# A change to a kernel

A Trainium2 kernel in raw Bass. Each change is traced through the code before it is run; then its result is given, and at the end why.

## The reference

~~~python
import numpy as np
import jax
import jax.numpy as jnp
def _softmax(x, axis=-1):
    return jax.nn.softmax(x, axis=axis)
def _gelu(x):
    return jax.nn.gelu(x, approximate=True)
def _silu(x):
    return jax.nn.silu(x)
def _sigmoid(x):
    return jax.nn.sigmoid(x)
def _layernorm(x, axis=-1, eps=1e-05):
    m = jnp.mean(x, axis=axis, keepdims=True)
    v = jnp.var(x, axis=axis, keepdims=True)
    return (x - m) / jnp.sqrt(v + eps)
def _scatter_add(tgt, idx, src, axis=0):
    return tgt.at[idx].add(src)
def _segment_sum(src, seg, n):
    return jax.ops.segment_sum(src, seg, n)
kernel_name = 'mk_cond_resid_d1_seqx_r2_a8e0ed'
def setup_inputs(seed: int=0):
    np.random.seed(seed)
    _w = jnp.asarray
    def _rec_inputs():
        import jax
        import jax.numpy as jnp
        _rk = jax.random.key(seed)
        x = -0.0001546 + 1 * jax.random.normal(jax.random.fold_in(_rk, 1), (8, 512, 512), jnp.float32)
        _lenS = 512 - jax.random.randint(jax.random.fold_in(_rk, 7), (8,), 0, max(1, 512 // 4) + 1, jnp.int32)
        _lenS2 = 512 - jax.random.randint(jax.random.fold_in(_rk, 8), (8,), 0, max(1, 512 // 4) + 1, jnp.int32)
        itok_B_1_98 = jax.random.randint(jax.random.fold_in(_rk, 11), (8,), 1, 99, jnp.int32)
        return (x, itok_B_1_98)
    x, itok_B_1_98 = _rec_inputs()
    def _L0_cond_setup():
        import jax, jax.numpy as jnp
        import numpy as np
        B = 128
        D = 512
        K = 100
        key = jax.random.key(seed)
        kx, kt, ks = jax.random.split(key, 3)
        x = jax.random.normal(kx, (B, D, D), dtype=jnp.float32)
        T = jax.random.normal(kt, (K, D, D), dtype=jnp.float32)
        fwd_steps = jax.random.randint(ks, (B,), 1, K + 1, dtype=jnp.int64)
        return {'x': x, 'fwd_steps': fwd_steps, 'T': T}
    _L0_cond_all = _L0_cond_setup()
    _L0_cond_in = {k: v for k, v in _L0_cond_all.items() if k in ('T',)}
    del _L0_cond_all
    return {'x': x, 'itok_B_1_98': itok_B_1_98, 'L0_cond_T': _L0_cond_in['T']}
def reference(x, itok_B_1_98, L0_cond_T):
    import jax
    import jax.numpy as jnp
    def _L0_cond_ref(x, fwd_steps, T):
        import jax, jax.numpy as jnp
        import numpy as np
        B = 128
        D = 512
        K = 100
        Tb = T[fwd_steps - 1]
        return jnp.einsum('bij,bjk->bik', Tb, x)
    x = x + _L0_cond_ref(x, itok_B_1_98, L0_cond_T)
    return x
_drawn_inputs = setup_inputs
def setup_inputs(seed=0):
    import zlib
    import numpy as np
    out = dict(_drawn_inputs(seed))
    spreads = {}
    factors = {}
    for name, (base, spread) in spreads.items():
        noise = np.random.default_rng([zlib.crc32(name.encode()), seed]).standard_normal(out[name].shape)
        drawn = base * np.exp(spread * noise) if base else spread * noise
        out[name] = jnp.asarray(drawn.astype(out[name].dtype))
    for name, factor in factors.items():
        out[name] = (out[name] * factor).astype(out[name].dtype)
    return out
~~~

## The kernel

This version passes the check below.

~~~python
import concourse.bass as bass
from concourse import mybir
from contextlib import ExitStack
def cond_resid(nc, x, itok, T, out):
    fp32 = mybir.dt.float32
    fp32r = mybir.dt.float32r
    ALU = mybir.AluOpType
    COPY = mybir.ActivationFunctionType.Copy
    B, D, _ = x.shape
    K = T.shape[0]
    P = 128
    N = D // P
    Q = 32
    G = P // Q
    UNITS = B * N
    PAIRS = UNITS // 2
    X_SLOTS, T_SLOTS, X_SETS, T_SETS, OUT_SLOTS = 4, 3, 3, 4, 2
    RADIX = 4096.0
    LEAN = 1.0 - 0.5 / RADIX
    BY_PE = [N, N - 1] + [1] * (B - 2)
    FIRST_X = [(0, 1), (1, 2), (2, 4)]
    WARM, REWARM = 4, 4
    HALVES = [slice(0, D // 2), slice(D // 2, D)]
    x_part = x.rearrange("b (p u) k -> b p u k", u=N)
    out_part = out.rearrange("b (p u) k -> b p u k", u=N)
    T_rows = T.rearrange("t (p n) j -> t p n j", n=N)
    T_part = T.rearrange("t (m q n) (g c) -> t n g q m c", n=N, q=Q, g=G)
    itok_row = itok.rearrange("(a b) -> a b", a=1)
    ctx = ExitStack()
    with ctx:
        sb = lambda name, shape, dt: ctx.enter_context(nc.sbuf_tensor(name, shape, dt))
        ps = lambda name, shape: ctx.enter_context(nc.psum_tensor(name, shape, fp32))
        sem = lambda name: ctx.enter_context(nc.semaphore(name))
        x_sb = [sb(f"x_sb{s}", [P, N, D], fp32) for s in range(X_SLOTS)]
        T_sb = [sb(f"T_sb{s}", [P, N, D], fp32) for s in range(T_SLOTS)]
        xH = [sb(f"xH{s}", [P, N, D], fp32r) for s in range(X_SETS)]
        xL = [sb(f"xL{s}", [P, N, D], fp32r) for s in range(X_SETS)]
        xD = [sb(f"xD{s}", [P, N, D], fp32r) for s in range(X_SETS)]
        TH_r = [sb(f"TH_r{s}", [P, 2, N, P], fp32r) for s in range(T_SETS)]
        TL = [sb(f"TL{s}", [P, 2, N, P], fp32r) for s in range(T_SETS)]
        TD_r = [sb(f"TD_r{s}", [P, 2, N, P], fp32r) for s in range(T_SETS)]
        out_sb = [sb(f"out_sb{s}", [P, N, D], fp32) for s in range(OUT_SLOTS)]
        eye = sb("eye", [P, P], fp32)
        itok_sb = sb("itok_sb", [1, B], itok.dtype)
        turned = ps("turned", [P, 2, N, P])
        xH_copy = ps("xH_copy", [P, 2, D])
        same = [ps(f"same{i}", [P, D]) for i in range(2)]
        diff = [ps(f"diff{i}", [P, D]) for i in range(2)]
        last_diff = [diff[(UNITS - 1) % 2], same[UNITS % 2]]
        eye_step = sem("eye_step")
        itok_loaded = sem("itok_loaded")
        x_loaded = [sem(f"x_loaded{s}") for s in range(X_SLOTS)]
        first_x_loaded = [sem(f"first_x_loaded{i}") for i in range(len(FIRST_X))]
        T_loaded = [[sem(f"T_loaded{s}_{n}") for n in range(N)] for s in range(T_SLOTS)]
        turned_by_pe = sem("turned_by_pe")
        turned_by_dve = sem("turned_by_dve")
        TH_ready = sem("TH_ready")
        TL_ready = sem("TL_ready")
        TD_ready = sem("TD_ready")
        xH_ready = sem("xH_ready")
        xH_copied = sem("xH_copied")
        first_xL_ready = sem("first_xL_ready")
        xL_ready = sem("xL_ready")
        xD_ready = sem("xD_ready")
        same_ready = sem("same_ready")
        seeded = sem("seeded")
        diff_ready = sem("diff_ready")
        last_diff_ready = sem("last_diff_ready")
        sum_ready = sem("sum_ready")
        stored = [sem(f"stored{s}") for s in range(OUT_SLOTS)]
        last_stored = sem("last_stored")
        block = ctx.enter_context(nc.Block())
        def single_units(k):
            return [2, 3] if k == 0 else []
        def T_pairs(k):
            return [p for p in {0: [], 1: [2, 3]}.get(k, [k + 2]) if p < PAIRS]
        def x_halves(k):
            return [h for h in [k + 2] if h < 2 * B]
        def xD_halves(k):
            return [h for h in [k + 1] if 2 <= h < 2 * B]
        def by_pe(U):
            return U % N < BY_PE[U // N]
        def turns_by_pe(U):
            return sum(by_pe(V) for V in range(U))
        def turns_by_dve(U):
            return U - turns_by_pe(U)
        def wait_turned(eng, U):
            eng.wait_ge(turned_by_pe, turns_by_pe(U))
            if turns_by_dve(U):
                eng.wait_ge(turned_by_dve, turns_by_dve(U))
        def T_transfers(b):
            if b == 0:
                return {0: (1, 1), 1: (2, 1), 2: (N, 1)}
            pe = BY_PE[b]
            return {n: (min(n + 2, pe), 1) for n in range(0, pe, 2)} | {n: (n + 1, G) for n in range(pe, N)}
        def wait_T_loaded(eng, U):
            b, n = U // N, U % N
            s = b % T_SLOTS
            first = max(f for f in T_transfers(b) if f <= n)
            count = sum(T_transfers(c)[first][1] for c in range(s, b + 1, T_SLOTS) if first in T_transfers(c))
            eng.wait_ge(T_loaded[s][first], 16 * count)
        def half(tiles, h):
            return tiles[h // 2 % X_SETS][:, 2 * (h % 2):2 * (h % 2) + 2]
        def load_x(eng, b, tiles=slice(0, N)):
            eng.dma_start(x_sb[b % X_SLOTS][:, tiles], x_part[b, :, tiles]).then_inc(x_loaded[b % X_SLOTS], 16)
        def load_T(eng, t, b):
            s = b % T_SLOTS
            for n, (end, pieces) in T_transfers(b).items():
                if pieces == 1:
                    eng.dma_start(T_sb[s][:, n:end], T_rows[bass.ds(t, 1), :, n:end].rearrange("a p n j -> (a p) n j")
                                  ).then_inc(T_loaded[s][n], 16)
                    continue
                for g in range(G):
                    eng.dma_start(T_sb[s][g * Q:(g + 1) * Q, n].rearrange("q (m c) -> q m c", m=G),
                                  T_part[bass.ds(t, 1), n, g].rearrange("a q m c -> (a q) m c")
                                  ).then_inc(T_loaded[s][n], 16)
        def store(eng, b, tiles, done, cols=slice(0, D)):
            eng.dma_start(out_part[b, :, tiles, cols], out_sb[b % OUT_SLOTS][:, tiles, cols]).then_inc(done, 16)
        @block.sync
        def _(sp):
            def matrix(entry):
                t = sp.value_load(entry) - 1
                t = t + (t < 0) * K
                t = t * (t > 0)
                t = t + (t > K - 1) * (K - 1 - t)
                return sp.snap(t, min_val=0, max_val=K - 1)
            t = matrix(itok_row[0:1, 0:1])
            load_T(sp, t, 0)
            load_x(sp, 1)
            sp.wait_ge(itok_loaded, 16)
            for b in range(1, T_SLOTS):
                load_T(sp, matrix(itok_sb[0:1, b:b + 1]), b)
            for b in range(B - 1):
                if b + T_SLOTS < B:
                    t = matrix(itok_sb[0:1, b + T_SLOTS:b + T_SLOTS + 1])
                    wait_turned(sp, (b + 1) * N)
                    load_T(sp, t, b + T_SLOTS)
                for n in (2, N):
                    sp.wait_ge(sum_ready, b * N + n)
                    store(sp, b, slice(n - 2, n), stored[b % OUT_SLOTS])
            sp.wait_ge(sum_ready, UNITS - 1)
            store(sp, B - 1, slice(N - 2, N - 1), last_stored)
            sp.wait_ge(sum_ready, UNITS + 1)
            store(sp, B - 1, slice(N - 1, N), last_stored, HALVES[1])
            sp.wait_ge(last_stored, 16 * 4)
            for s in range(OUT_SLOTS):
                sp.wait_ge(stored[s], 32 * ((B - 2 - s) // OUT_SLOTS + 1))
        @block.scalar
        def _(act):
            def cut_first_x(u):
                act.wait_ge(first_x_loaded[min(u, 2)], 16)
                nc.scalar.activation(xH[0][:, u], x_sb[0][:, u], COPY, scale=LEAN).then_inc(xH_ready, 1)
            def cut_x_half(h):
                b = h // 2
                act.wait_ge(x_loaded[b % X_SLOTS], 16 * ((b - 1) // X_SLOTS + 1))
                if b >= X_SETS:
                    act.wait_ge(same_ready, (b - X_SETS + 1) * N)
                i = 2 * (h % 2)
                nc.scalar.activation(half(xH, h), x_sb[b % X_SLOTS][:, i:i + 2], COPY, scale=LEAN).then_inc(xH_ready, 2)
            def copy_xH_half(h):
                act.wait_ge(xH_ready, 2 * h + 2)
                if h:
                    act.wait_ge(xD_ready, 2 * h)
                nc.scalar.activation(xH_copy[:], half(xH, h).bitcast(fp32), COPY).then_inc(xH_copied, 2)
            def cut_T(U):
                wait_turned(act, U + 1)
                if U >= 2:
                    act.wait_ge(TL_ready, U - 1)
                nc.scalar.activation(TH_r[U // 2][:, U % 2], turned[:, U % 2], COPY, scale=LEAN / RADIX).then_inc(TH_ready, 1)
            def cut_T_pair(p):
                wait_turned(act, 2 * p + 2)
                if p >= T_SETS:
                    act.wait_ge(same_ready, 2 * (p - T_SETS) + 2)
                    act.wait_ge(TD_ready, 2 * (p - T_SETS) + 2)
                nc.scalar.activation(TH_r[p % T_SETS][:], turned[:], COPY, scale=LEAN / RADIX).then_inc(TH_ready, 2)
            def seed(U):
                act.wait_ge(same_ready, U + 1)
                if U >= 2:
                    act.wait_ge(sum_ready, U - 1)
                if U < UNITS - 1:
                    nc.scalar.activation(diff[U % 2][:], same[U % 2][:], COPY, scale=-(RADIX + 1.0)).then_inc(seeded, 1)
                    return
                act.wait_ge(seeded, U)
                for bank, cols in zip(last_diff, HALVES):
                    nc.scalar.activation(bank[:, cols], same[U % 2][:, cols], COPY, scale=-(RADIX + 1.0)).then_inc(seeded, 1)
            for done, (u, end) in zip(first_x_loaded, FIRST_X):
                act.dma_start(x_sb[0][:, u:end], x_part[0, :, u:end]).then_inc(done, 16)
            act.dma_start(itok_sb[:], itok_row).then_inc(itok_loaded, 16)
            for u in range(N):
                cut_first_x(u)
            cut_T(0)
            copy_xH_half(0)
            cut_T(1)
            copy_xH_half(1)
            for k in range(PAIRS):
                b = k // 2
                seed(2 * k)
                for U in single_units(k)[:1]:
                    cut_T(U)
                x_first = k % 2 or k == 2
                if x_first:
                    for h in x_halves(k):
                        cut_x_half(h)
                for p in T_pairs(k)[:1]:
                    cut_T_pair(p)
                if not x_first:
                    for h in x_halves(k):
                        cut_x_half(h)
                if k % 2 == 0 and k and b + 2 < B:
                    if b >= 2:
                        act.wait_ge(sum_ready, (b - 1) * N)
                    load_x(act, b + 2)
                seed(2 * k + 1)
                for U in single_units(k)[1:]:
                    cut_T(U)
                for h in x_halves(k):
                    copy_xH_half(h)
                for p in T_pairs(k)[1:]:
                    cut_T_pair(p)
                if k == 0:
                    load_x(act, 2)
            act.wait_ge(sum_ready, (B - 1) * N + 2)
            store(act, B - 1, slice(0, 2), last_stored)
            act.wait_ge(sum_ready, UNITS)
            store(act, B - 1, slice(N - 1, N), last_stored, HALVES[0])
        @block.gpsimd
        def _(pool):
            nc.gpsimd.memset(eye[:], 0.0).then_inc(eye_step, 1)
            pool.wait_ge(eye_step, 1)
            nc.gpsimd.affine_select(out=eye[:], in_=eye[:], compare_op=ALU.not_equal, fill=1.0,
                                    base=0, pattern=[[-1, P]], channel_multiplier=1).then_inc(eye_step, 1)
            def cut_x_half(h):
                b, i = h // 2, 2 * (h % 2)
                pool.wait_ge(xH_ready, 2 * h + 2)
                nc.gpsimd.tensor_tensor(half(xL, h), x_sb[b % X_SLOTS][:, i:i + 2], half(xH, h).bitcast(fp32),
                                        ALU.subtract).then_inc(xL_ready, 2)
            def cut_T(U):
                pool.wait_ge(TL_ready, U + 1)
                nc.gpsimd.tensor_tensor(TD_r[U // 2][:, U % 2], TH_r[U // 2][:, U % 2].bitcast(fp32),
                                        TL[U // 2][:, U % 2].bitcast(fp32), ALU.subtract).then_inc(TD_ready, 1)
            def cut_T_pair(p):
                s = p % T_SETS
                pool.wait_ge(TL_ready, 2 * p + 2)
                if p >= T_SETS:
                    pool.wait_ge(diff_ready, 2 * (p - T_SETS) + 2)
                nc.gpsimd.tensor_tensor(TD_r[s][:], TH_r[s][:].bitcast(fp32), TL[s][:].bitcast(fp32), ALU.subtract
                                        ).then_inc(TD_ready, 2)
            cut_T(0)
            cut_T(1)
            for k in range(PAIRS):
                for U in single_units(k)[:1]:
                    cut_T(U)
                for h in x_halves(k):
                    cut_x_half(h)
                for U in single_units(k)[1:]:
                    cut_T(U)
                for p in T_pairs(k):
                    cut_T_pair(p)
        @block.vector
        def _(dve):
            def first_xL(u):
                dve.wait_ge(xH_ready, u + 1)
                nc.vector.tensor_tensor(xL[0][:, u], x_sb[0][:, u], xH[0][:, u].bitcast(fp32), ALU.subtract
                                        ).then_inc(first_xL_ready, 1)
            def cut_x_half(h):
                if h < 2:
                    dve.wait_ge(first_xL_ready, 2 * h + 2)
                else:
                    dve.wait_ge(xL_ready, 2 * h - N + 2)
                dve.wait_ge(xH_copied, 2 * h + 2)
                if h // 2 >= X_SETS:
                    dve.wait_ge(diff_ready, (h // 2 - X_SETS + 1) * N)
                nc.vector.scalar_tensor_tensor(half(xD, h), half(xL, h).bitcast(fp32), -RADIX, xH_copy[:],
                                               ALU.mult, ALU.add).then_inc(xD_ready, 2)
            def turn(U):
                b, n = U // N, U % N
                wait_T_loaded(dve, U)
                dve.wait_ge(TL_ready, U - 1)
                nc.vector.transpose(turned[:, U % 2].rearrange("p u (m q) -> p m u q", q=Q),
                                    T_sb[b % T_SLOTS][:, n].rearrange("p (m c u) -> p m u c", c=Q, u=N)
                                    ).then_inc(turned_by_dve, 1)
            def turn_pair(p):
                for U in (2 * p, 2 * p + 1):
                    if not by_pe(U):
                        turn(U)
            def cut_T(U):
                dve.wait_ge(TH_ready, U + 1)
                nc.vector.scalar_tensor_tensor(TL[U // 2][:, U % 2], TH_r[U // 2][:, U % 2].bitcast(fp32), -RADIX,
                                               turned[:, U % 2], ALU.mult, ALU.add).then_inc(TL_ready, 1)
            def cut_T_pair(p):
                s = p % T_SETS
                dve.wait_ge(TH_ready, 2 * p + 2)
                nc.vector.scalar_tensor_tensor(TL[s][:], TH_r[s][:].bitcast(fp32), -RADIX, turned[:],
                                               ALU.mult, ALU.add).then_inc(TL_ready, 2)
            def sum_up(U):
                b, n = U // N, U % N
                dve.wait_ge(diff_ready, U + 1)
                if n == 0 and b >= OUT_SLOTS:
                    dve.wait_ge(stored[b % OUT_SLOTS], 32 * (b // OUT_SLOTS))
                nc.vector.tensor_tensor(out_sb[b % OUT_SLOTS][:, n], x_sb[b % X_SLOTS][:, n], diff[U % 2][:],
                                        ALU.subtract).then_inc(sum_ready, 1)
            for u in range(N):
                first_xL(u)
            cut_T(0)
            cut_x_half(0)
            cut_T(1)
            cut_x_half(1)
            for k in range(PAIRS):
                for p in T_pairs(k)[:1]:
                    turn_pair(p)
                for h in xD_halves(k):
                    cut_x_half(h)
                if k:
                    sum_up(2 * k - 1)
                for U in single_units(k):
                    cut_T(U)
                for p in T_pairs(k)[:1]:
                    cut_T_pair(p)
                for p in T_pairs(k)[1:]:
                    turn_pair(p)
                sum_up(2 * k)
                for p in T_pairs(k)[1:]:
                    cut_T_pair(p)
            for i, cols in enumerate(HALVES):
                dve.wait_ge(last_diff_ready, i + 1)
                nc.vector.tensor_tensor(out_sb[(B - 1) % OUT_SLOTS][:, N - 1, cols], x_sb[(B - 1) % X_SLOTS][:, N - 1, cols],
                                        last_diff[i][:, cols], ALU.subtract).then_inc(sum_ready, 1)
        @block.tensor
        def _(pe):
            def warm_up():
                for i in range(2):
                    for j in range(N):
                        nc.tensor.matmul(diff[i][:, j * P:(j + 1) * P], eye[:], eye[:], start=(j == 0), stop=(j == N - 1))
                rewarm(WARM)
            def rewarm(times):
                for _ in range(times):
                    nc.tensor.matmul(same[1][:, 0:P], eye[:], eye[:], start=True, stop=True)
            def turn(U):
                s, n = U // N % T_SLOTS, U % N
                wait_T_loaded(pe, U)
                if U >= 2:
                    pe.wait_ge(TL_ready, U - 1)
                rows = T_sb[s][:, n].rearrange("p (c j) -> p j c", j=N)
                for j in range(N):
                    done = nc.tensor.transpose(turned[:, U % 2, j], rows[:, j], eye[:])
                done.then_inc(turned_by_pe, 1)
            def turn_pair(p):
                for U in (2 * p, 2 * p + 1):
                    if by_pe(U):
                        turn(U)
            def multiply_high(U):
                b, n = U // N, U % N
                p, i, s = U // 2 % T_SETS, U % 2, b % X_SETS
                if U >= 2:
                    pe.wait_ge(seeded, U - 1)
                pe.wait_ge(TH_ready, U + 1)
                for j in range(N):
                    if n == 0:
                        pe.wait_ge(xH_ready, b * N + j + 1)
                    nc.tensor.matmul(same[U % 2][:], TH_r[p][:, i, j], xH[s][:, j], start=(j == 0), stop=False)
            def multiply_low(U):
                b, n = U // N, U % N
                p, i, s = U // 2 % T_SETS, U % 2, b % X_SETS
                pe.wait_ge(TL_ready, U + 1)
                for j in range(N):
                    if n == 0 and b == 0:
                        pe.wait_ge(first_xL_ready, j + 1)
                    elif n == 0:
                        pe.wait_ge(xL_ready, (b - 1) * N + j + 1)
                    done = nc.tensor.matmul(same[U % 2][:], TL[p][:, i, j], xL[s][:, j], start=False, stop=(j == N - 1))
                done.then_inc(same_ready, 1)
            def multiply_diff(U):
                b, n = U // N, U % N
                p, i, s = U // 2 % T_SETS, U % 2, b % X_SETS
                pe.wait_ge(seeded, U + 1)
                pe.wait_ge(TD_ready, U + 1)
                for j in range(N):
                    if n == 0:
                        pe.wait_ge(xD_ready, b * N + j + 1)
                    done = nc.tensor.matmul(diff[U % 2][:], TD_r[p][:, i, j], xD[s][:, j], start=False,
                                            stop=(j == N - 1), skip_group_check=True)
                done.then_inc(diff_ready, 1)
            def multiply_last_diff(U):
                p, i, s = U // 2 % T_SETS, U % 2, U // N % X_SETS
                pe.wait_ge(seeded, U + 2)
                pe.wait_ge(TD_ready, U + 1)
                for bank, cols in zip(last_diff, HALVES):
                    for j in range(N):
                        done = nc.tensor.matmul(bank[:, cols], TD_r[p][:, i, j], xD[s][:, j, cols], start=False,
                                                stop=(j == N - 1), skip_group_check=True)
                    done.then_inc(last_diff_ready, 1)
            pe.wait_ge(eye_step, 2)
            warm_up()
            turn(0)
            rewarm(REWARM)
            for k in range(PAIRS):
                multiply_high(2 * k)
                if k == 0:
                    turn(1)
                multiply_low(2 * k)
                for U in single_units(k)[:1]:
                    turn(U)
                for p in T_pairs(k)[:1]:
                    if k != 2:
                        turn_pair(p)
                if k:
                    multiply_diff(2 * k - 1)
                if k == 2:
                    turn_pair(T_pairs(k)[0])
                multiply_high(2 * k + 1)
                multiply_low(2 * k + 1)
                for U in single_units(k)[1:]:
                    turn(U)
                multiply_diff(2 * k)
                for p in T_pairs(k)[1:]:
                    turn_pair(p)
            multiply_last_diff(UNITS - 1)
def kernel(x, itok_B_1_98, L0_cond_T):
    import numpy as np
    import concourse.bacc as bacc
    from concourse.bass_utils import run_bass_kernel_spmd
    nc = bacc.Bacc("TRN2", target_bir_lowering=False, num_devices=1)
    arrays, args = {}, []
    for name, a in (("x", x), ("itok", itok_B_1_98), ("T", L0_cond_T)):
        arrays[name] = np.ascontiguousarray(a)
        args.append(nc.dram_tensor(name, arrays[name].shape, mybir.dt.from_np(arrays[name].dtype),
                                   kind="ExternalInput").ap())
    out = nc.dram_tensor("out", arrays["x"].shape, mybir.dt.float32, kind="ExternalOutput").ap()
    cond_resid(nc, *args, out)
    return run_bass_kernel_spmd(nc, [arrays], core_ids=[0]).results[0]["out"]
~~~

## The check

Each version is built for the chip and then run in the instruction-level simulator with its race detector on. The run must end, and the outputs must be finite and agree with the reference within bounds. A version can fail by a data race, a semaphore race, a deadlock, NaN or inf, wrong values, a read of memory that it has not written, or a refusal by the build. The simulator fills memory that was never written with NaN and refuses most reads of bytes that still belong to an earlier tile. The race detector takes semaphore waits and drains, with what follows from them, as order. Queue order serves between TensorE's matmuls and transposes, except in the row-tile case below; on another engine it does not order a compute instruction's write after an earlier compute instruction's read, whatever the distance. It also counts as data races, when nothing orders them, two engines on one PSUM bank and 32-partition quadrant, reads included; two matmuls from different row tiles of one tiling mode into one bank and quadrant; and two Pool instructions in which different Q7 cores both read or both write the same 16 partitions, the cores being counted from each operand's start partition. A wait on an engine's compute instruction covers its earlier compute instructions. Most reads of SBUF or PSUM bytes last written under another tensor's name are refused, padding included.

## Change 1, to the kernel above

~~~diff
--- before.py
+++ after.py
@@ -17,9 +17,10 @@
     X_SLOTS, T_SLOTS, X_SETS, T_SETS, OUT_SLOTS = 4, 3, 3, 4, 2
     RADIX = 4096.0
     LEAN = 1.0 - 0.5 / RADIX
-    BY_PE = [N, N - 1] + [1] * (B - 2)
+    BY_PE = [N, N - 1] + [0] * (B - 2)
+    FLAT_SLOTS = 2
     FIRST_X = [(0, 1), (1, 2), (2, 4)]
-    WARM, REWARM = 4, 4
+    WARM, REWARM = 7, 3
     HALVES = [slice(0, D // 2), slice(D // 2, D)]
     x_part = x.rearrange("b (p u) k -> b p u k", u=N)
     out_part = out.rearrange("b (p u) k -> b p u k", u=N)
@@ -42,6 +43,7 @@
         out_sb = [sb(f"out_sb{s}", [P, N, D], fp32) for s in range(OUT_SLOTS)]
         eye = sb("eye", [P, P], fp32)
         itok_sb = sb("itok_sb", [1, B], itok.dtype)
+        T_flat = [sb(f"T_flat{s}", [P, D], fp32) for s in range(FLAT_SLOTS)]
         turned = ps("turned", [P, 2, N, P])
         xH_copy = ps("xH_copy", [P, 2, D])
         same = [ps(f"same{i}", [P, D]) for i in range(2)]
@@ -52,6 +54,7 @@
         x_loaded = [sem(f"x_loaded{s}") for s in range(X_SLOTS)]
         first_x_loaded = [sem(f"first_x_loaded{i}") for i in range(len(FIRST_X))]
         T_loaded = [[sem(f"T_loaded{s}_{n}") for n in range(N)] for s in range(T_SLOTS)]
+        flattened = sem("flattened")
         turned_by_pe = sem("turned_by_pe")
         turned_by_dve = sem("turned_by_dve")
         TH_ready = sem("TH_ready")
@@ -80,6 +83,9 @@
             return [h for h in [k + 1] if 2 <= h < 2 * B]
         def by_pe(U):
             return U % N < BY_PE[U // N]
+        flat_pairs = list(range(2 * len([n for n in BY_PE if n]), PAIRS))
+        def flattens(k):
+            return [p for p in {1: [4], 2: [5, 6]}.get(k, [k + 4]) if p in flat_pairs]
         def turns_by_pe(U):
             return sum(by_pe(V) for V in range(U))
         def turns_by_dve(U):
@@ -162,6 +168,14 @@
                 if h:
                     act.wait_ge(xD_ready, 2 * h)
                 nc.scalar.activation(xH_copy[:], half(xH, h).bitcast(fp32), COPY).then_inc(xH_copied, 2)
+            def flatten(p):
+                U, i = 2 * p + 1, flat_pairs.index(p)
+                wait_T_loaded(act, U)
+                if i >= FLAT_SLOTS:
+                    act.wait_ge(turned_by_dve, turns_by_dve(2 * flat_pairs[i - FLAT_SLOTS] + 2))
+                nc.scalar.activation(T_flat[i % FLAT_SLOTS].rearrange("p (m u c) -> p m u c", m=G, u=N),
+                                     T_sb[U // N % T_SLOTS][:, U % N].rearrange("p (m c u) -> p m u c", c=Q, u=N), COPY
+                                     ).then_inc(flattened, 1)
             def cut_T(U):
                 wait_turned(act, U + 1)
                 if U >= 2:
@@ -197,15 +211,10 @@
                 seed(2 * k)
                 for U in single_units(k)[:1]:
                     cut_T(U)
-                x_first = k % 2 or k == 2
-                if x_first:
-                    for h in x_halves(k):
-                        cut_x_half(h)
+                for h in x_halves(k):
+                    cut_x_half(h)
                 for p in T_pairs(k)[:1]:
                     cut_T_pair(p)
-                if not x_first:
-                    for h in x_halves(k):
-                        cut_x_half(h)
                 if k % 2 == 0 and k and b + 2 < B:
                     if b >= 2:
                         act.wait_ge(sum_ready, (b - 1) * N)
@@ -219,6 +228,8 @@
                     cut_T_pair(p)
                 if k == 0:
                     load_x(act, 2)
+                for p in flattens(k):
+                    flatten(p)
             act.wait_ge(sum_ready, (B - 1) * N + 2)
             store(act, B - 1, slice(0, 2), last_stored)
             act.wait_ge(sum_ready, UNITS)
@@ -274,10 +285,15 @@
                                                ALU.mult, ALU.add).then_inc(xD_ready, 2)
             def turn(U):
                 b, n = U // N, U % N
-                wait_T_loaded(dve, U)
+                if U % 2 and U // 2 in flat_pairs:
+                    i = flat_pairs.index(U // 2)
+                    dve.wait_ge(flattened, i + 1)
+                    rows = T_flat[i % FLAT_SLOTS].rearrange("p (m u c) -> p m u c", m=G, u=N)
+                else:
+                    wait_T_loaded(dve, U)
+                    rows = T_sb[b % T_SLOTS][:, n].rearrange("p (m c u) -> p m u c", c=Q, u=N)
                 dve.wait_ge(TL_ready, U - 1)
-                nc.vector.transpose(turned[:, U % 2].rearrange("p u (m q) -> p m u q", q=Q),
-                                    T_sb[b % T_SLOTS][:, n].rearrange("p (m c u) -> p m u c", c=Q, u=N)
+                nc.vector.transpose(turned[:, U % 2].rearrange("p u (m q) -> p m u q", q=Q), rows
                                     ).then_inc(turned_by_dve, 1)
             def turn_pair(p):
                 for U in (2 * p, 2 * p + 1):
~~~

### Trace

1. Hunks in order.
- `BY_PE` becomes `[4, 3, 0, 0, 0, 0, 0, 0]`; `FLAT_SLOTS = 2`; `WARM, REWARM = 7, 3`. This touches `T_transfers`, `by_pe`, the turn counts, and bank `same[1]`.
- New SBUF buffers `T_flat[0..1]`, [128, 512] fp32, 2 KiB per partition each.
- New semaphore `flattened`.
- New `flat_pairs` and `flattens(k)`.
- New ScalarE `flatten(p)`: reads `T_sb`, writes `T_flat`, increments `flattened` by 1.
- The `x_first` branches go; `cut_x_half` always precedes `cut_T_pair`.
- `flatten` is called at the end of each ScalarE trip.
- VectorE `turn(U)` takes odd units of flat pairs from `T_flat` after waiting on `flattened`.

2. Sizes: B = 8, N = 4, UNITS = 32, PAIRS = 16. `T_transfers(b)` for b >= 2 has pe = 0, so it is `{n: (n+1, 4)}` for n = 0..3. Does `wait_T_loaded` count right? Slot 0 holds b = 0, 3, 6. At b = 3, n = 0: 1 + 4 pieces, so 80. At n = 3, key 3 is absent for b = 0, so 64. Slot 1 holds b = 1, 4, 7. At b = 4, n = 1: key 1 is absent from `T_transfers(1)`, so 64, which matches the four DMAs into `T_loaded[1][1]`. The waits always ask for the full total. This closes.

3. Turn counts. PE turns U = 0..6 (7 turns), VectorE turns U = 7..31. `wait_turned(10)` asks PE 7 and VectorE 3 (U = 7, 8, 9). Does reloading `T_sb` wait for the new ScalarE reader? SP does `wait_turned(sp, (b + 1) * N)`. An odd unit's `turn` follows a wait on `flattened`, so this depends on that wait meaning the right flatten. Left to step 6.

4. `T_flat` layout. ScalarE writes the view `p (m u c) -> p m u c`, offset 128m + 32u + c, from `T_sb` column 128m + 4c + u. VectorE reads the same `T_flat` view, so blocks and order equal those of the direct read. Both operands are fp32 in SBUF with three free dims, and the copy has scale 1. Space: 192 KiB of large tiles plus `eye` and `itok_sb`, then 4 KiB more: about 196.5 KiB against the ≈208 KiB usable that the Trainium skill gives (SBUF page). It fits, and no PSUM is added: `turned` 2, `xH_copy` 2, `same` 2, `diff` 2 banks.

5. Which trips flatten which pair? `flat_pairs = list(range(2 * 2, 16))` is 4..15. `flattens(k)` is `{1: [4], 2: [5, 6]}.get(k, [k + 4])` filtered by `flat_pairs`.
- k = 0: key 0 is absent, so the default `[4]`; 4 is in `flat_pairs`. Pair 4 is flattened.
- k = 1: `[4]` again.
- k = 2: `[5, 6]`. k = 3: `[7]`. k = 11: `[15]`. k = 12: `[16]`, filtered out.

So `flatten(4)` runs twice and thirteen increments are made for twelve pairs. The dictionary at k = 1 does not suppress the default at k = 0, and the call `for p in flattens(k)` sits in the loop body with no guard on k.

6. Values of `flattened`: 1 after pair 4 (k = 0), 2 after pair 4 again (k = 1), 3 after pair 5, 4 after pair 6, 5 after pair 7. VectorE waits `flattened, i + 1`: pair 4 wants 1, pair 5 wants 2, pair 6 wants 3. Every wait is met one flatten early. Pair 5's `turn(11)` reads `T_flat[1]` after only the second copy into `T_flat[0]`, while `T_flat[1]` is first written by the third flatten.

7. Is some other edge supplying the missing order? First conflict: the second `flatten(4)`, end of ScalarE trip k = 1, writes `T_flat[0]`; `turn(9)`, start of VectorE trip k = 2, reads it. VectorE before that read has done `cut_T_pair(3)`, which waits `TH_ready` 8. That increment comes from ScalarE's `cut_T_pair(3)` in `T_pairs(1)[1:]`, which is issued before the flatten of the same trip. `sum_up(2)` waits `diff_ready` 3, which rests on `seed(2)` of k = 1, also earlier. `turn(9)` itself waits `flattened` 1 and `TL_ready` 8. None of these covers the second flatten. In the other direction, `flatten(4)` has i = 0, so `if i >= FLAT_SLOTS` gives it no wait on `turned_by_dve`. The write and read are unordered.

8. Second conflict: `flatten(5)`, end of ScalarE k = 2, writes `T_flat[1]`; `turn(11)`, VectorE k = 3, reads it after `flattened` 2. VectorE's preceding `sum_up(4)` waits `diff_ready` 5, which rests on `seed(4)` early in ScalarE k = 2. `cut_T_pair(4)` rests on ScalarE's `cut_T_pair(4)`, also before the flatten. Again no edge. Would the simulator's timing read unwritten bytes? VectorE has `sum_up(3)`, `cut_T_pair(4)`, `sum_up(4)` and `turn(10)` to pass, while ScalarE needs `copy_xH_half(4)` and one 512-element copy after `xD_ready` 8. The copy probably lands in time, so finite values are likely. The missing order stands whatever the timing.

9. Hang check on the extra call. At k = 0 `flatten(4)` waits `T_loaded[2][1]` at 64. SP issues that load after `itok_loaded`, which ScalarE started before its loop, so the wait is met. `flatten(6)` at k = 2 waits `turned_by_dve` 3: `turn(9)` opens VectorE k = 2 and needs only pair 3's `TL_ready`, so it proceeds. `flatten(14)` at k = 10 needs the load of b = 7, which SP issues after `sum_ready` 16, from `sum_up(15)` at VectorE k = 8. No cycle appears.

10. The reordered cuts: at k = 4, `cut_x_half(6)` waits `same_ready` 4 and `x_loaded[3]`, loaded at k = 2. Both are earlier than the pair it now precedes, so no cycle. `WARM`/`REWARM` only change the number of identity matmuls into `same[1]`, which PE later restarts with `start=True`.

11. Both halves of `turned` now come from VectorE from U = 8 on. `turn(8)` and `turn(9)` wait `TL_ready` 7 and 8. VectorE's own `cut_T_pair(3)` raises the count to 8, after ScalarE's read of those banks by way of `TH_ready`. PE's last transposes lie behind the same chain. No bank conflict is found here.

12. Weighing: the default of `.get(k, [k + 4])` at k = 0 duplicates `flatten(4)` and shifts every `flattened` count by one. The first result is an unordered ScalarE write and VectorE read of `T_flat[0]`, then the same on `T_flat[1]` for pair 5. These hold on every schedule. A read of unwritten `T_flat[1]` is possible but depends on timing, so a data race is the forecast.

Verdict before the run: it fails with a data race (chance of passing: 4 in 100).

### Result

The version failed with a data race.

~~~text
RaceCondition: Single-core race (core 0)
READ(T_flat0) without proper synchronization with prior op WRITE(T_flat0) which is Activation instruction #27, but this READ is only synchronized with Activation instructions through #26.
Prior Instruction I-875 : ACT Activation wait:S[T_loaded2_1]>=64 out=[dt.float32@T_flat0_set:[[512, 128], [1, 512]]] in=[dt.float32@T_sb2_set+512:[[2048, 128], [128, 4], [1, 4], [4, 32]], 0, 1, 0] func=ActivationFunctionType.Copy  update:S[flattened]++1
Current Instruction I-1265 : DVE StreamTranspose wait:S[TL_ready]>=8 out=[dt.float32@turned_set+512:[[1024, 128], [32, 4], [128, 4], [1, 32]]] in=[dt.float32@T_flat0_set:[[512, 128], [1, 512]]]  update:S[turned_by_dve]++1
~~~

## Trying a fix

Steps 5 to 7 found this fault: Activation #27 (I-875) is the second `flatten(4)`, writing `T_flat0` in trip 1, and I-1265 is `turn(9)`, covered only through #26, `cut_T_pair(3)`. The repair makes `flattens(0)` empty, which also realigns every later `flattened` count.

~~~diff
--- before.py
+++ after.py
@@ -86,5 +86,5 @@
         flat_pairs = list(range(2 * len([n for n in BY_PE if n]), PAIRS))
         def flattens(k):
-            return [p for p in {1: [4], 2: [5, 6]}.get(k, [k + 4]) if p in flat_pairs]
+            return [p for p in {0: [], 1: [4], 2: [5, 6]}.get(k, [k + 4]) if p in flat_pairs]
         def turns_by_pe(U):
             return sum(by_pe(V) for V in range(U))
~~~

Pairs 4 to 15 are now flattened once each, so `flattened` reaches `i + 1` exactly when pair `4 + i` is copied. Reuse of a slot waits for the turn two pairs back, which opens the same VectorE trip, so no cycle appears. No space is added. The remaining risk is a second fault in the reordered `cut_x_half` calls or the `T_sb` reloads that the first race hid; their waits were followed and hold. Chance of passing: 92 in 100.

The patched version passed the check.

The run confirms that `0: []` cures the fault: the patched version passed, though it was not run on a chip. Only the redundant copy goes; the change and its overlap stay. A guard on k at `for p in flattens(k)` would serve as well. `WARM, REWARM` and the reordered `cut_x_half` calls passed with the rest, and no run tested them alone.

## Why change 1 failed

A wait for a count orders only the increments it counts and what is ordered before them. The message shows that the second copy lies beyond what the read's waits cover; the code gives the counts. Before the change `turn(U)` read `T_sb` directly behind `wait_T_loaded`. The Trainium skill's architecture page says engines synchronize only through semaphores, so with the shifted count nothing on a chip holds `turn(11)` until `flatten(5)` has written `T_flat[1]`, and its result can be wrong.

The trace in hindsight. The forecast of a data race was right. Step 5 decided it by evaluating `flattens(0)`, and step 7 found the pair that the run reported.

Step 8 is false in "ScalarE needs `copy_xH_half(4)` and one 512-element copy after `xD_ready` 8": `seed(5)` comes first and waits `sum_ready` 4, reached only by `sum_up(3)`, after `cut_x_half(3)`. Its "probably lands in time" is a guess.

Step 9 is false in "`turn(9)` opens VectorE k = 2 and needs only pair 3's `TL_ready`": `turn(8)` opens the trip, and `turn(9)` also waits `flattened` 1, as step 7 says. The no-cycle finding survives.

The missing order on `T_flat[1]` follows from the code, but no run reported it; the patched version has the count right.

To carry over. When a change adds a producer scheduled by a table with a default, evaluate the table at every loop index, the first included, and compare the total increments with the consumers' wait values. A duplicated call makes every later wait pass one step early.
